# Pacing of the embedding-row gathers on the GpSimd queue in the DLRM tower kernel

A Trainium2 kernel in raw Bass, reviewed for correctness before it was run.

## The reference

~~~python
import numpy as np
import jax
import jax.numpy as jnp
def _softmax(x, axis=-1):
    return jax.nn.softmax(x, axis=axis)
def _gelu(x):
    return jax.nn.gelu(x, approximate=True)
def _silu(x):
    return jax.nn.silu(x)
def _sigmoid(x):
    return jax.nn.sigmoid(x)
def _layernorm(x, axis=-1, eps=1e-05):
    m = jnp.mean(x, axis=axis, keepdims=True)
    v = jnp.var(x, axis=axis, keepdims=True)
    return (x - m) / jnp.sqrt(v + eps)
def _scatter_add(tgt, idx, src, axis=0):
    return tgt.at[idx].add(src)
def _segment_sum(src, seg, n):
    return jax.ops.segment_sum(src, seg, n)
kernel_name = 'mk_dlrm_tower_d1_rec_r8_cc8c44'
def setup_inputs(seed: int=0):
    np.random.seed(seed)
    _w = jnp.asarray
    def _rec_inputs():
        import jax
        import jax.numpy as jnp
        _tk = jax.random.key(seed)
        dense_ctx = jax.random.normal(jax.random.fold_in(_tk, 190), (512, 16), jnp.float32)
        ids = jnp.stack([jax.random.randint(jax.random.fold_in(_tk, 200 + f), (512,), 0, v, jnp.int32) for f, v in enumerate([125000, 12500, 12500, 1250, 1000, 1250, 1000, 1000, 1000, 1250, 1250, 1000, 1000, 1250, 1250, 1000, 1250, 12500, 1250, 1250, 1000, 1000, 1250, 12500, 12500, 12500, 12500])], axis=1)
        tbl_0 = 0.05 * jax.random.normal(jax.random.fold_in(_tk, 500 + 0), (125000, 128), jnp.float32)
        tbl_1 = 0.05 * jax.random.normal(jax.random.fold_in(_tk, 500 + 1), (12500, 128), jnp.float32)
        tbl_2 = 0.05 * jax.random.normal(jax.random.fold_in(_tk, 500 + 2), (12500, 128), jnp.float32)
        tbl_3 = 0.05 * jax.random.normal(jax.random.fold_in(_tk, 500 + 3), (1250, 128), jnp.float32)
        tbl_4 = 0.05 * jax.random.normal(jax.random.fold_in(_tk, 500 + 4), (1000, 128), jnp.float32)
        tbl_5 = 0.05 * jax.random.normal(jax.random.fold_in(_tk, 500 + 5), (1250, 128), jnp.float32)
        tbl_6 = 0.05 * jax.random.normal(jax.random.fold_in(_tk, 500 + 6), (1000, 128), jnp.float32)
        tbl_7 = 0.05 * jax.random.normal(jax.random.fold_in(_tk, 500 + 7), (1000, 128), jnp.float32)
        tbl_8 = 0.05 * jax.random.normal(jax.random.fold_in(_tk, 500 + 8), (1000, 128), jnp.float32)
        tbl_9 = 0.05 * jax.random.normal(jax.random.fold_in(_tk, 500 + 9), (1250, 128), jnp.float32)
        tbl_10 = 0.05 * jax.random.normal(jax.random.fold_in(_tk, 500 + 10), (1250, 128), jnp.float32)
        tbl_11 = 0.05 * jax.random.normal(jax.random.fold_in(_tk, 500 + 11), (1000, 128), jnp.float32)
        tbl_12 = 0.05 * jax.random.normal(jax.random.fold_in(_tk, 500 + 12), (1000, 128), jnp.float32)
        tbl_13 = 0.05 * jax.random.normal(jax.random.fold_in(_tk, 500 + 13), (1250, 128), jnp.float32)
        tbl_14 = 0.05 * jax.random.normal(jax.random.fold_in(_tk, 500 + 14), (1250, 128), jnp.float32)
        tbl_15 = 0.05 * jax.random.normal(jax.random.fold_in(_tk, 500 + 15), (1000, 128), jnp.float32)
        tbl_16 = 0.05 * jax.random.normal(jax.random.fold_in(_tk, 500 + 16), (1250, 128), jnp.float32)
        tbl_17 = 0.05 * jax.random.normal(jax.random.fold_in(_tk, 500 + 17), (12500, 128), jnp.float32)
        tbl_18 = 0.05 * jax.random.normal(jax.random.fold_in(_tk, 500 + 18), (1250, 128), jnp.float32)
        tbl_19 = 0.05 * jax.random.normal(jax.random.fold_in(_tk, 500 + 19), (1250, 128), jnp.float32)
        tbl_20 = 0.05 * jax.random.normal(jax.random.fold_in(_tk, 500 + 20), (1000, 128), jnp.float32)
        tbl_21 = 0.05 * jax.random.normal(jax.random.fold_in(_tk, 500 + 21), (1000, 128), jnp.float32)
        tbl_22 = 0.05 * jax.random.normal(jax.random.fold_in(_tk, 500 + 22), (1250, 128), jnp.float32)
        tbl_23 = 0.05 * jax.random.normal(jax.random.fold_in(_tk, 500 + 23), (12500, 128), jnp.float32)
        tbl_24 = 0.05 * jax.random.normal(jax.random.fold_in(_tk, 500 + 24), (12500, 128), jnp.float32)
        tbl_25 = 0.05 * jax.random.normal(jax.random.fold_in(_tk, 500 + 25), (12500, 128), jnp.float32)
        tbl_26 = 0.05 * jax.random.normal(jax.random.fold_in(_tk, 500 + 26), (12500, 128), jnp.float32)
        _rk = jax.random.fold_in(_tk, 7)
        W_top1 = 0.0521996 * jax.random.normal(jax.random.fold_in(_tk, 801), (367, 512), jnp.float32)
        W_top2 = 0.0441942 * jax.random.normal(jax.random.fold_in(_tk, 802), (512, 256), jnp.float32)
        W_top3 = 0.0625 * jax.random.normal(jax.random.fold_in(_tk, 803), (256, 1), jnp.float32)
        b_top1 = jnp.zeros((512,), jnp.float32)
        b_top2 = jnp.zeros((256,), jnp.float32)
        return (dense_ctx, ids, tbl_0, tbl_1, tbl_2, tbl_3, tbl_4, tbl_5, tbl_6, tbl_7, tbl_8, tbl_9, tbl_10, tbl_11, tbl_12, tbl_13, tbl_14, tbl_15, tbl_16, tbl_17, tbl_18, tbl_19, tbl_20, tbl_21, tbl_22, tbl_23, tbl_24, tbl_25, tbl_26, W_top1, b_top1, W_top2, b_top2, W_top3)
    dense_ctx, ids, tbl_0, tbl_1, tbl_2, tbl_3, tbl_4, tbl_5, tbl_6, tbl_7, tbl_8, tbl_9, tbl_10, tbl_11, tbl_12, tbl_13, tbl_14, tbl_15, tbl_16, tbl_17, tbl_18, tbl_19, tbl_20, tbl_21, tbl_22, tbl_23, tbl_24, tbl_25, tbl_26, W_top1, b_top1, W_top2, b_top2, W_top3 = _rec_inputs()
    def _L0_rec_setup():
        import jax, jax.numpy as jnp
        import numpy as np
        def _tri_indices(num_feas):
            return np.array([i * num_feas + j for j in range(1, num_feas) for i in range(j)], dtype=np.int32)
        key = jax.random.key(seed)
        batch, num_feas, embed_dim = (2048, 27, 128)
        inputs = jax.random.normal(key, (batch, num_feas, embed_dim), dtype=jnp.float32)
        return {'inputs': inputs, 'num_feas': num_feas}
    _L0_rec_all = _L0_rec_setup()
    _L0_rec_in = {k: v for k, v in _L0_rec_all.items() if k in ()}
    del _L0_rec_all
    return {'dense_ctx': dense_ctx, 'ids': ids, 'tbl_0': tbl_0, 'tbl_1': tbl_1, 'tbl_2': tbl_2, 'tbl_3': tbl_3, 'tbl_4': tbl_4, 'tbl_5': tbl_5, 'tbl_6': tbl_6, 'tbl_7': tbl_7, 'tbl_8': tbl_8, 'tbl_9': tbl_9, 'tbl_10': tbl_10, 'tbl_11': tbl_11, 'tbl_12': tbl_12, 'tbl_13': tbl_13, 'tbl_14': tbl_14, 'tbl_15': tbl_15, 'tbl_16': tbl_16, 'tbl_17': tbl_17, 'tbl_18': tbl_18, 'tbl_19': tbl_19, 'tbl_20': tbl_20, 'tbl_21': tbl_21, 'tbl_22': tbl_22, 'tbl_23': tbl_23, 'tbl_24': tbl_24, 'tbl_25': tbl_25, 'tbl_26': tbl_26, 'W_top1': W_top1, 'b_top1': b_top1, 'W_top2': W_top2, 'b_top2': b_top2, 'W_top3': W_top3}
def reference(dense_ctx, ids, tbl_0, tbl_1, tbl_2, tbl_3, tbl_4, tbl_5, tbl_6, tbl_7, tbl_8, tbl_9, tbl_10, tbl_11, tbl_12, tbl_13, tbl_14, tbl_15, tbl_16, tbl_17, tbl_18, tbl_19, tbl_20, tbl_21, tbl_22, tbl_23, tbl_24, tbl_25, tbl_26, W_top1, b_top1, W_top2, b_top2, W_top3):
    import jax
    import jax.numpy as jnp
    def _L0_rec_ref(inputs, num_feas):
        import jax, jax.numpy as jnp
        import numpy as np
        def _tri_indices(num_feas):
            return np.array([i * num_feas + j for j in range(1, num_feas) for i in range(j)], dtype=np.int32)
        dot = jnp.einsum('bnd,bmd->bnm', inputs, inputs)
        idx = jnp.asarray(_tri_indices(num_feas))
        flat = dot.reshape(inputs.shape[0], num_feas * num_feas)
        return flat[:, idx]
    e = jnp.stack([tbl_0[ids[:, 0]], tbl_1[ids[:, 1]], tbl_2[ids[:, 2]], tbl_3[ids[:, 3]], tbl_4[ids[:, 4]], tbl_5[ids[:, 5]], tbl_6[ids[:, 6]], tbl_7[ids[:, 7]], tbl_8[ids[:, 8]], tbl_9[ids[:, 9]], tbl_10[ids[:, 10]], tbl_11[ids[:, 11]], tbl_12[ids[:, 12]], tbl_13[ids[:, 13]], tbl_14[ids[:, 14]], tbl_15[ids[:, 15]], tbl_16[ids[:, 16]], tbl_17[ids[:, 17]], tbl_18[ids[:, 18]], tbl_19[ids[:, 19]], tbl_20[ids[:, 20]], tbl_21[ids[:, 21]], tbl_22[ids[:, 22]], tbl_23[ids[:, 23]], tbl_24[ids[:, 24]], tbl_25[ids[:, 25]], tbl_26[ids[:, 26]]], axis=1)
    z = _L0_rec_ref(e, 27)
    z = z.reshape(z.shape[0], -1)
    h = jnp.concatenate([z, dense_ctx], axis=1)
    h = jnp.maximum(h @ W_top1 + b_top1, 0.0)
    h = jnp.maximum(h @ W_top2 + b_top2, 0.0)
    y = h @ W_top3
    return y
_drawn_inputs = setup_inputs
def setup_inputs(seed=0):
    import zlib
    import numpy as np
    out = dict(_drawn_inputs(seed))
    spreads = {'b_top1': (0.0, 0.1), 'b_top2': (0.0, 0.1)}
    factors = {}
    for name, (base, spread) in spreads.items():
        noise = np.random.default_rng([zlib.crc32(name.encode()), seed]).standard_normal(out[name].shape)
        drawn = base * np.exp(spread * noise) if base else spread * noise
        out[name] = jnp.asarray(drawn.astype(out[name].dtype))
    for name, factor in factors.items():
        out[name] = (out[name] * factor).astype(out[name].dtype)
    return out
~~~

## The kernel before

This version passed the check below.

~~~python
from contextlib import ExitStack
import numpy as np
import concourse.bass as bass
from concourse import mybir
F32 = mybir.dt.float32
F32R = mybir.dt.float32r
I32 = mybir.dt.int32
ALU = mybir.AluOpType
ACT = mybir.ActivationFunctionType
P = 128
QUAD = 32
QUADS = P // QUAD
LOOKED_UP_TABLES = [4, 6, 3, 7, 8, 5, 11, 12, 9, 15, 20, 10, 21]
PLACES = [f for f in range(27) if f not in LOOKED_UP_TABLES] + LOOKED_UP_TABLES
LOOKED_UP = [*range(27 - len(LOOKED_UP_TABLES), 27)]
ROWS_K = 125
def runs(features):
    out = []
    for n, f in enumerate(features):
        if out and out[-1][1] + out[-1][2] == f:
            out[-1][2] += 1
        else:
            out.append([n, f, 1])
    return out
SLOTS = 7
MOVED_SLOTS = 3
K_SLOTS = SLOTS - MOVED_SLOTS
SHORT = QUADS * MOVED_SLOTS - 2
GAP = QUAD - SHORT
def laid_w1(W1, pair_rows):
    n_out, CTX_ROWS = W1.shape[1], (W1.shape[0] - len(pair_rows)) // 2
    laid = np.zeros((P, K_SLOTS, n_out), W1.dtype)
    row = 0
    for j in range(1, len(PLACES)):
        a, q = divmod(j + 1, QUADS)
        at = QUAD * q + (GAP if a < MOVED_SLOTS else 0)
        laid[at:at + j, a if a < MOVED_SLOTS else a - MOVED_SLOTS] = W1[pair_rows[row:row + j]]
        row += j
    for q in range(2):
        laid[QUAD * q + GAP:QUAD * q + GAP + CTX_ROWS, 0] = W1[row:row + CTX_ROWS]
        row += CTX_ROWS
    return laid.reshape(P, -1)
def build_tower(nc, ids, ids_looked_up, dense_ctx_t, tables, W1, b1, W2, b2, W3, out):
    batch, FEATS = ids.shape
    D = tables[0].shape[1]
    TILES = batch // P
    CTX = dense_ctx_t.shape[0]
    H1, H2 = W2.shape
    H1C, H2C = H1 // P, H2 // P
    assert SLOTS == (FEATS - 1 + 1) // QUADS + 1
    UNMOVED = K_SLOTS - 1
    assert QUADS * 2 * MOVED_SLOTS - 2 <= GAP
    FIRST_SLOT = [1, 1, 0, 0]
    CTX_ROWS = CTX // 2
    assert CTX_ROWS <= SHORT
    gathered_features = [f for f in range(FEATS) if f not in LOOKED_UP]
    FGROUPS = [gathered_features[n:n + 4] for n in range(0, len(gathered_features), 4)]
    NFG = len(FGROUPS)
    def group(t, g):
        return FGROUPS[g]
    def rows_gathered(t, g):
        return 16 * sum(len(group(i, g)) for i in range(t + 1))
    NK = len(LOOKED_UP)
    assert NFG == 4
    CHS = [tables[f].shape[0] // ROWS_K for f in LOOKED_UP]
    SIZES = sorted(set(CHS))
    SPRAY = 120
    EMB_RING = 3
    AFTER_LOOKUPS = [0, 1, 2, 3, 5, 6, 7, 9, 10, 11, 13]
    AFTER_UNITS = [3, 5, 7, 8, 10]
    RING = 3
    EARLY = 2
    WARM = 5
    DVE_CHS = [ch - 1 for ch in CHS]
    SG = QUADS
    UNITG = 8
    UNITS = P // (SG * UNITG)
    WIDTH = SG * (FEATS - 1)
    ROWS = QUAD * (SG - 1) + FEATS - 1
    with ExitStack() as ctx:
        def sb(name, shape, dt=F32):
            return ctx.enter_context(nc.sbuf_tensor(name, shape, dt))
        def pb(name, shape):
            return ctx.enter_context(nc.psum_tensor(name, shape, F32))
        def sem(name):
            return ctx.enter_context(nc.semaphore(name))
        ids_sb = sb("ids_sb", [P, TILES, FEATS], I32)
        emb = sb("emb", [P, EMB_RING, sum(map(len, FGROUPS)), D])
        embT = sb("embT", [P, TILES, P, QUAD])
        table = sb("table", [P, RING, SIZES[-1], D])
        id_rows_r = sb("id_rows_r", [P, batch], F32R)
        pick = sb("pick", [P, NK, P], F32R)
        idrel = sb("idrel", [P, 2, batch])
        hi = sb("hi", [P, 2, SIZES[-1], D], F32R)
        lo = sb("lo", [P, 2, SIZES[-1], D], F32R)
        onehot = sb("onehot", [P, 2, SIZES[-1] * batch], F32R)
        base_i = sb("base_i", [P, 2], I32)
        base_f = sb("base_f", [P, 2])
        pairs = sb("pairs", [P, 2, SLOTS, P])
        w1_sb = sb("w1_sb", [P, K_SLOTS, H1])
        w2_sb = sb("w2_sb", [P, H1C, H2])
        w3_sb = sb("w3_sb", [P, H2C])
        b1_sb = sb("b1_sb", [P, H1C])
        b2_sb = sb("b2_sb", [P, H2C])
        h1T = sb("h1T", [P, 2, H1C, P])
        h2T = sb("h2T", [P, 2, H2C, P])
        y_sb = sb("y_sb", [P, TILES])
        ident = sb("ident", [P, P])
        blank = sb("blank", [P, P])
        warm = sb("warm", [P, 1])
        chunk = sb("chunk", [P, 2])
        near = sb("near", [P, batch])
        id_rows = near[:, :].bitcast(I32)
        tr_ps = pb("tr_ps", [P, 2, 4, P])
        gram_ps = pb("gram_ps", [P, 2, UNITG, P])
        acc = pb("acc", [P, 2, 4 * P])
        ids_loaded = sem("ids_loaded")
        first_part_loaded = sem("first_part_loaded")
        table_loaded = [sem(f"table_loaded{r}") for r in range(RING)]
        gathered = [sem(f"gathered{g}") for g in range(NFG)]
        pads_zeroed = sem("pads_zeroed")
        blank_ready = sem("blank_ready")
        ident_zero = sem("ident_zero")
        ident_ready = sem("ident_ready")
        base_i_ready = sem("base_i_ready")
        base_f_ready = sem("base_f_ready")
        idrel_ready = sem("idrel_ready")
        near_ready = sem("near_ready")
        chunk_ready = sem("chunk_ready")
        weights_loaded = sem("weights_loaded")
        w1_loaded = sem("w1_loaded")
        onehot_by_dve = sem("onehot_by_dve")
        onehot_by_act = sem("onehot_by_act")
        id_rows_loaded = sem("id_rows_loaded")
        id_rows_zeroed = sem("id_rows_zeroed")
        id_rows_ready = sem("id_rows_ready")
        pick_ready = sem("pick_ready")
        ids_spread = sem("ids_spread")
        hi_ready = sem("hi_ready")
        lo_ready = sem("lo_ready")
        looked_up = sem("looked_up")
        vectors_out = sem("vectors_out")
        transposed = sem("transposed")
        embT_by = [sem("embT_by_dve"), sem("embT_by_act")]
        gram_done = sem("gram_done")
        pairs_by_dve = sem("pairs_by_dve")
        pairs_by_act = sem("pairs_by_act")
        rows_moved = [sem("rows_moved0"), sem("rows_moved1")]
        pairs_zeroed = sem("pairs_zeroed")
        ctx_loaded = sem("ctx_loaded")
        h1_done = sem("h1_done")
        relu1_by_act = sem("relu1_by_act")
        relu1_by_dve = sem("relu1_by_dve")
        h2_done = sem("h2_done")
        relu2_by_act = sem("relu2_by_act")
        relu2_by_dve = sem("relu2_by_dve")
        y_done = sem("y_done")
        y_copied = sem("y_copied")
        stored = sem("stored")
        ORDER = [(t, g) for t in range(TILES) for g in range(NFG)]
        AT_LOOKUP = {2: ORDER[0], 3: ORDER[1], 4: ORDER[2], 5: ORDER[3], 7: ORDER[4], 8: ORDER[5], 9: ORDER[6], 11: ORDER[7], 12: ORDER[8]}
        def tr(t, groups):
            return [("transposes", t, g) for g in groups if (t, g) in ORDER[len(AT_LOOKUP):]]
        STEPS = tr(0, range(NFG)) + tr(1, range(NFG)) + [("gram", 0, n) for n in range(UNITS)]
        for t in range(1, TILES - 1):
            STEPS += [("gram", t, 0), ("gram", t, 1)] + tr(t + 1, [0]) + [("gram", t, 2), ("h1", t - 1, None)]
            STEPS += tr(t + 1, [1]) + [("h2", t - 1, None)]
            STEPS += [("gram half 0", t, 3)] + tr(t + 1, [2]) + [("y", t - 1, None)]
            STEPS += tr(t + 1, [3]) + [("gram half 1", t, 3)]
        t = TILES - 1
        STEPS += [("gram", t, u) for u in range(UNITS)]
        STEPS += [("h1", t - 1, None), ("h1 unmoved slot", t, None), ("h2", t - 1, None), ("h1", t, None),
                  ("y", t - 1, None), ("h2", t, None), ("y", t, None)]
        MOVES = QUADS
        def parts(k):
            return [slice(0, CHS[k] // 2), slice(CHS[k] // 2, CHS[k])] if k < EARLY else [slice(0, CHS[k])]
        def parts_to(k):
            return k + min(k, EARLY)
        def one_hot(k, c):
            return onehot[0:ROWS_K, k % 2, batch * c:batch * (c + 1)]
        def spread_ps(k):
            return gram_ps[:, k % 2, 0:4, :].rearrange("p u c -> p (u c)")[:, 0:batch]
        def own(k):
            n = SIZES.index(CHS[k])
            return slice(n, n + 1)
        def tr_index(t, g):
            return t * NFG + g
        LAST = TILES - 1
        def h1_ps(t, n):
            return acc[:, n // 2, P * (n % 2):P * (n % 2 + 1)] if t < LAST else gram_ps[:, n // 2, 4 * (n % 2), :]
        def h2_ps(t, m):
            return tr_ps[:, m, 0, :] if t == LAST - 1 else acc[:, m, 2 * P:3 * P]
        def y_ps(t):
            return acc[:, 0, 3 * P + t:3 * P + t + 1] if t < LAST - 1 else gram_ps[:, 0, 0, t:t + 1]
        def h1_read(t, n):
            return H1C * t + (n + 1 if t == LAST else 2 * (n // 2 + 1))
        block = ctx.enter_context(nc.Block())
        @block.sync
        def _(sp):
            def load_table(k):
                f, r = LOOKED_UP[k], k % RING
                if k >= RING:
                    sp.wait_ge(lo_ready, parts_to(k - RING + 1))
                src = tables[f].rearrange("(p c) d -> p c d", c=CHS[k])
                for n, c in enumerate(parts(k) if k == 0 else [slice(0, CHS[k])]):
                    landed = first_part_loaded if k == 0 and n == 0 else table_loaded[r]
                    sp.dma_start(table[0:SPRAY, r, c, :], src[0:SPRAY, c, :]).then_inc(landed, 16)
                    sp.dma_start(table[SPRAY:ROWS_K, r, c, :], src[SPRAY:, c, :]).then_inc(landed, 16)
            sp.dma_start(ids_sb[:, :, :], ids.rearrange("(p t) f -> p t f", t=TILES)).then_inc(ids_loaded, 16)
            for k in range(RING):
                load_table(k)
            def load_context(t):
                for q in range(2):
                    sp.dma_start(pairs[QUAD * q:QUAD * q + CTX_ROWS, t % 2, 0, :],
                                 dense_ctx_t[CTX_ROWS * q:CTX_ROWS * (q + 1), t, :]).then_inc(ctx_loaded, 16)
            sp.dma_start(b1_sb[:, :], b1).then_inc(weights_loaded, 16)
            sp.dma_start(b2_sb[:, :], b2).then_inc(weights_loaded, 16)
            sp.dma_start(w3_sb[:, :], W3).then_inc(weights_loaded, 16)
            for k in range(RING, NK):
                load_table(k)
            sp.dma_start(w1_sb[:, :, :], W1.rearrange("p (a n) -> p a n", a=K_SLOTS)).then_inc(w1_loaded, 16)
            sp.dma_start(w2_sb[:, :, :], W2.rearrange("(c k) n -> k c n", k=P)).then_inc(weights_loaded, 16)
            sp.wait_ge(pairs_zeroed, 1)
            load_context(0)
            load_context(1)
            for t in range(TILES):
                sp.wait_ge(pairs_by_dve, UNITS * (t + 1))
                sp.wait_ge(pairs_by_act, UNITS * (t + 1))
                sp.wait_ge(ctx_loaded, 16 * 2 * min(t + 2, TILES))
                for q in range(QUADS):
                    sp.dma_start(pairs[QUAD * q + GAP:QUAD * (q + 1), t % 2, MOVED_SLOTS:2 * MOVED_SLOTS, :],
                                 pairs[QUAD * q:QUAD * q + SHORT, t % 2, 0:MOVED_SLOTS, :]).then_inc(rows_moved[t % 2], 16)
                if t + 2 < TILES:
                    sp.wait_ge(rows_moved[t % 2], 16 * MOVES * (t // 2 + 1))
                    load_context(t + 2)
            sp.wait_ge(y_copied, 2)
            sp.dma_start(out.rearrange("(p t) o -> p (t o)", t=TILES), y_sb[:, :]).then_inc(stored, 16)
            sp.wait_ge(stored, 16)
        @block.gpsimd
        def _(pool):
            for n, ch in enumerate(SIZES):
                nc.gpsimd.iota(base_i[:, n:n + 1], pattern=[[0, 1]], base=0,
                               channel_multiplier=-ch).then_inc(base_i_ready, 1)
            nc.gpsimd.memset(ident[:, :], 0.0).then_inc(ident_zero, 1)
            pool.wait_ge(ident_zero, 1)
            nc.gpsimd.affine_select(out=ident[:, :], in_=ident[:, :], compare_op=ALU.not_equal, fill=1.0,
                                    base=0, pattern=[[-1, P]], channel_multiplier=1).then_inc(ident_ready, 1)
            nc.gpsimd.memset(embT[:, 0:TILES // 2, :, FEATS:QUAD], 0.0).then_inc(pads_zeroed, 1)
            pool.wait_ge(ids_loaded, 16)
            for t in range(TILES):
                for g in range(NFG):
                    if t > 0:
                        pool.wait_ge(gathered[g], rows_gathered(t - 1, g))
                    if t >= EMB_RING:
                        pool.wait_ge(transposed, tr_index(t - EMB_RING, g) + 1)
                    n = tr_index(t, g)
                    if 0 < n < len(AFTER_LOOKUPS):
                        pool.wait_ge(looked_up, AFTER_LOOKUPS[n])
                    elif n > 0:
                        pool.wait_ge(gram_done, AFTER_UNITS[n - len(AFTER_LOOKUPS)])
                    for f in group(t, g):
                        pool.indirect_dma_start(emb[:, t % EMB_RING, gathered_features.index(f), :], None, tables[f],
                                                bass.IndirectOffsetOnAxis(ids_sb[:, t, f:f + 1], 0),
                                                ).then_inc(gathered[g], 16)
        @block.tensor
        def _(pe):
            def transposes(t, g):
                n = tr_index(t, g)
                pe.wait_ge(gathered[g], rows_gathered(t, g))
                if n >= 2:
                    pe.wait_ge(embT_by[n % 2], n // 2)
                first = sum(map(len, FGROUPS[:g]))
                for k in range(len(group(t, g))):
                    last = nc.tensor.transpose(tr_ps[:, n % 2, k, :], emb[:, t % EMB_RING, first + k, :], ident[:, :])
                last.then_inc(transposed, 1)
            def spread_ids(k):
                if k >= 2:
                    pe.wait_ge(idrel_ready, k - 1)
                nc.tensor.matmul(spread_ps(k), pick[:, k, :], id_rows_r[:, :],
                                 start=True, stop=True).then_inc(ids_spread, 1)
            def look_up(k):
                b = k % 2
                if k >= 2:
                    pe.wait_ge(vectors_out, k - 1)
                for c in range(CHS[k]):
                    for n, part in enumerate(parts(k)):
                        if c == part.start:
                            pe.wait_ge(hi_ready, parts_to(k) + n + 1)
                    if c < DVE_CHS[k]:
                        pe.wait_ge(onehot_by_dve, sum(DVE_CHS[:k]) + c + 1)
                    else:
                        pe.wait_ge(onehot_by_act, k + 1)
                    nc.tensor.matmul(acc[:, b, 0:batch], hi[0:ROWS_K, b, c, :], one_hot(k, c),
                                     start=(c == 0), stop=False)
                for c in range(CHS[k]):
                    for n, part in enumerate(parts(k)):
                        if c == part.start:
                            pe.wait_ge(lo_ready, parts_to(k) + n + 1)
                    last = nc.tensor.matmul(acc[:, b, 0:batch], lo[0:ROWS_K, b, c, :], one_hot(k, c),
                                            start=False, stop=(c == CHS[k] - 1))
                last.then_inc(looked_up, 1)
            def gram(t, n, groups):
                if t == 0 and n == 0:
                    pe.wait_ge(vectors_out, NK)
                    pe.wait_ge(pads_zeroed, 2)
                if n == 0:
                    count = tr_index(t + 1, 0)
                    pe.wait_ge(embT_by[0], -(-count // 2))
                    pe.wait_ge(embT_by[1], count // 2)
                u = UNITS * t + n
                if u >= 2:
                    pe.wait_ge(pairs_by_dve, u - 1)
                    pe.wait_ge(pairs_by_act, u - 1)
                vectors = embT[:, t, :, :].rearrange("d p f -> d (p f)")
                for g in groups:
                    p0 = SG * (UNITG * n + g)
                    last = nc.tensor.matmul(gram_ps[0:ROWS, u % 2, g, 0:WIDTH], vectors[:, QUAD * p0:QUAD * p0 + ROWS],
                                            embT[:, t, p0:p0 + SG, 1:FEATS], start=True, stop=True)
                if g == UNITG - 1:
                    last.then_inc(gram_done, 1)
            def h1(t, slots):
                pe.wait_ge(pairs_by_dve, UNITS * (t + 1))
                pe.wait_ge(pairs_by_act, UNITS * (t + 1))
                pe.wait_ge(w1_loaded, 16)
                for n in range(H1C):
                    for a in slots:
                        if n == 0 and a == 0:
                            pe.wait_ge(rows_moved[t % 2], 16 * MOVES * (t // 2 + 1))
                        last = nc.tensor.matmul(h1_ps(t, n),
                                                w1_sb[:, a, P * n:P * (n + 1)], pairs[:, t % 2, a + MOVED_SLOTS, :],
                                                start=(a == UNMOVED), stop=(a == UNMOVED - 1))
                    if a == UNMOVED - 1:
                        last.then_inc(h1_done, 1)
            def h2(t):
                pe.wait_ge(weights_loaded, 16 * 4)
                if t == LAST:
                    pe.wait_ge(relu1_by_act, 2 * t)
                    pe.wait_ge(relu1_by_dve, 2 * t)
                if t < LAST - 1:
                    pe.wait_ge(relu1_by_act, 2 * t + 2)
                for m in range(H2C):
                    for c in range(H1C):
                        if m == 0:
                            pe.wait_ge(relu1_by_act if c < 2 else relu1_by_dve, 2 * t + c % 2 + 1)
                        last = nc.tensor.matmul(h2_ps(t, m), w2_sb[:, c, P * m:P * (m + 1)], h1T[:, t % 2, c, :],
                                                start=(c == 0), stop=(c == H1C - 1))
                    last.then_inc(h2_done, 1)
            def y(t):
                if t == LAST - 1:
                    pe.wait_ge(relu1_by_act, 2 * TILES)
                for m in range(H2C):
                    pe.wait_ge((relu2_by_act, relu2_by_dve)[m], t + 1)
                    last = nc.tensor.matmul(y_ps(t), h2T[:, t % 2, m, :], w3_sb[:, m:m + 1],
                                            start=(m == 0), stop=(m == H2C - 1))
                last.then_inc(y_done, 1)
            pe.wait_ge(blank_ready, 1)
            for _ in range(WARM):
                nc.tensor.matmul(tr_ps[:, 1, 0, :], blank[:, :], blank[:, :], start=True, stop=True)
            pe.wait_ge(ident_ready, 1)
            pe.wait_ge(pick_ready, 1)
            pe.wait_ge(id_rows_ready, 1)
            spread_ids(0)
            spread_ids(1)
            for k in range(NK):
                if k in AT_LOOKUP:
                    transposes(*AT_LOOKUP[k])
                look_up(k)
                if k + 2 < NK:
                    spread_ids(k + 2)
            for kind, t, arg in STEPS:
                if kind == "transposes":
                    transposes(t, arg)
                elif kind == "gram":
                    gram(t, arg, range(UNITG))
                elif kind == "gram half 0":
                    gram(t, arg, range(UNITG // 2))
                elif kind == "gram half 1":
                    gram(t, arg, range(UNITG // 2, UNITG))
                elif kind == "h1 unmoved slot":
                    h1(t, [UNMOVED])
                elif kind == "h1":
                    h1(t, range(UNMOVED) if t == LAST else [UNMOVED, *range(UNMOVED)])
                elif kind == "h2":
                    h2(t)
                elif kind == "y":
                    y(t)
        def move_pairs(copy, t, n, s):
            view = gram_ps[QUAD * s:QUAD * s + FEATS - 1, (UNITS * t + n) % 2, :, :]
            c0 = (P // SG) * s + UNITG * n
            for q in range(QUADS):
                a = FIRST_SLOT[q]
                col = (FEATS - 1) * s + QUADS * a + q - 2
                src = view[:, :, col:col + QUADS * (SLOTS - 1 - a) + 1:QUADS]
                last = copy(pairs[QUAD * q:QUAD * q + FEATS - 1, t % 2, a:SLOTS, c0:c0 + UNITG],
                            src.rearrange("r g a -> r a g"))
            return last
        def move_vectors(copy, t, g):
            for k, f, n in runs(group(t, g)):
                last = copy(embT[:, t, :, f:f + n],
                            tr_ps[:, tr_index(t, g) % 2, k:k + n, :].rearrange("d f p -> d p f"))
            return last
        @block.vector
        def _(dve):
            def transposes(t, g):
                if tr_index(t, g) % 2 == 0:
                    dve.wait_ge(transposed, tr_index(t, g) + 1)
                    move_vectors(nc.vector.tensor_copy, t, g).then_inc(embT_by[0], 1)
            nc.vector.memset(blank[:, :], 0.0).then_inc(blank_ready, 1)
            for n, ch in enumerate(SIZES):
                nc.vector.memset(chunk[:, n:n + 1], -float(ch - 1)).then_inc(chunk_ready, 1)
            nc.vector.memset(id_rows_r[:, :].bitcast(F32), 0.0).then_inc(id_rows_zeroed, 1)
            dve.wait_ge(base_i_ready, 2)
            nc.vector.tensor_copy(base_f[:, :], base_i[:, :]).then_inc(base_f_ready, 1)
            dve.wait_ge(ident_ready, 1)
            nc.vector.tensor_copy(pick[:, :, :], ident[:, 0:NK].unsqueeze(2).broadcast_to([P, NK, P])).then_inc(pick_ready, 1)
            dve.wait_ge(id_rows_loaded, 16)
            dve.wait_ge(id_rows_zeroed, 1)
            nc.vector.tensor_copy(id_rows_r[0:NK, :], id_rows[0:NK]).then_inc(id_rows_ready, 1)
            nc.vector.memset(pairs[:, :, 0, :], 0.0)
            nc.vector.memset(pairs[:, :, SLOTS - 1, :], 0.0).then_inc(pairs_zeroed, 1)
            nc.vector.memset(embT[:, TILES // 2:, :, FEATS:QUAD], 0.0).then_inc(pads_zeroed, 1)
            for k in range(NK):
                r, b = k % RING, k % 2
                dve.wait_ge(idrel_ready, k + 1)
                if k >= 2:
                    dve.wait_ge(looked_up, k - 1)
                for c in range(DVE_CHS[k]):
                    nc.vector.tensor_scalar(one_hot(k, c), idrel[0:ROWS_K, b, 0:batch], float(c), None,
                                            ALU.is_equal).then_inc(onehot_by_dve, 1)
                for n, c in enumerate(parts(k)):
                    dve.wait_ge(hi_ready, parts_to(k) + n + 1)
                    nc.vector.tensor_tensor(lo[0:ROWS_K, b, c, :], table[0:ROWS_K, r, c, :], hi[0:ROWS_K, b, c, :],
                                            ALU.subtract).then_inc(lo_ready, 1)
                if k - 1 in AT_LOOKUP:
                    transposes(*AT_LOOKUP[k - 1])
            if NK - 1 in AT_LOOKUP:
                transposes(*AT_LOOKUP[NK - 1])
            for kind, t, arg in STEPS:
                if kind == "transposes":
                    transposes(t, arg)
                elif kind in ("gram", "gram half 1"):
                    if t >= 2 and arg == 0:
                        dve.wait_ge(h1_done, H1C * (t - 1))
                    dve.wait_ge(gram_done, UNITS * t + arg + 1)
                    for s in (0, 1):
                        last = move_pairs(nc.vector.tensor_copy, t, arg, s)
                    last.then_inc(pairs_by_dve, 1)
                elif kind == "h1":
                    dve.wait_ge(weights_loaded, 16 * 4)
                    for n in (2, 3):
                        dve.wait_ge(h1_done, h1_read(t, n))
                        nc.vector.tensor_scalar(h1T[:, t % 2, n, :], h1_ps(t, n), b1_sb[:, n:n + 1], 0.0,
                                                ALU.add, ALU.max).then_inc(relu1_by_dve, 1)
                elif kind == "h2":
                    dve.wait_ge(h2_done, 2 * t + 2)
                    nc.vector.tensor_scalar(h2T[:, t % 2, 1, :], h2_ps(t, 1), b2_sb[:, 1:2], 0.0,
                                            ALU.add, ALU.max).then_inc(relu2_by_dve, 1)
            dve.wait_ge(y_done, TILES)
            nc.vector.tensor_copy(y_sb[:, LAST - 1:TILES], gram_ps[:, 0, 0, LAST - 1:TILES]).then_inc(y_copied, 1)
        @block.scalar
        def _(act):
            def transposes(t, g):
                if tr_index(t, g) % 2 == 1:
                    act.wait_ge(transposed, tr_index(t, g) + 1)
                    move_vectors(nc.scalar.copy, t, g).then_inc(embT_by[1], 1)
            def vectors(k):
                act.wait_ge(looked_up, k + 1)
                nc.scalar.copy(embT[:, :, :, LOOKED_UP[k]],
                               acc[:, k % 2, 0:batch].rearrange("d (t p) -> d t p", p=P)).then_inc(vectors_out, 1)
            act.dma_start(id_rows[0:NK], ids_looked_up).then_inc(id_rows_loaded, 16)
            act.wait_ge(chunk_ready, 2)
            nc.scalar.activation(warm[:, :], chunk[:, 0:1], ACT.Square)
            act.wait_ge(base_f_ready, 1)
            for k in range(NK):
                r, b = k % RING, k % 2
                act.wait_ge(ids_spread, k + 1)
                if k >= 2:
                    act.wait_ge(looked_up, k - 1)
                nc.scalar.activation(idrel[0:ROWS_K, b, 0:batch], spread_ps(k)[0:ROWS_K, :],
                                     ACT.Identity, bias=base_f[0:ROWS_K, own(k)]).then_inc(idrel_ready, 1)
                for n, c in enumerate(parts(k)):
                    if k == 0 and n == 0:
                        act.wait_ge(first_part_loaded, 16 * 2)
                    else:
                        act.wait_ge(table_loaded[r], 16 * 2 * (k // RING + 1))
                    nc.scalar.copy(hi[0:ROWS_K, b, c, :], table[0:ROWS_K, r, c, :]).then_inc(hi_ready, 1)
                act.wait_ge(idrel_ready, k + 1)
                nc.scalar.activation(near[0:ROWS_K, 0:batch], idrel[0:ROWS_K, b, 0:batch], ACT.Square,
                                     bias=chunk[0:ROWS_K, own(k)]).then_inc(near_ready, 1)
                act.wait_ge(near_ready, k + 1)
                nc.scalar.activation(one_hot(k, CHS[k] - 1), near[0:ROWS_K, 0:batch], ACT.Relu,
                                     bias=1.0, scale=-1.0).then_inc(onehot_by_act, 1)
                if k >= 1:
                    vectors(k - 1)
                if k - 1 in AT_LOOKUP:
                    transposes(*AT_LOOKUP[k - 1])
            if NK - 1 in AT_LOOKUP:
                transposes(*AT_LOOKUP[NK - 1])
            vectors(NK - 1)
            for kind, t, arg in STEPS:
                if kind == "transposes":
                    transposes(t, arg)
                elif kind in ("gram", "gram half 1"):
                    if t >= 2 and arg == 0:
                        act.wait_ge(h1_done, H1C * (t - 1))
                    act.wait_ge(gram_done, UNITS * t + arg + 1)
                    for s in (2, 3):
                        last = move_pairs(nc.scalar.copy, t, arg, s)
                    last.then_inc(pairs_by_act, 1)
                elif kind == "h1":
                    act.wait_ge(weights_loaded, 16 * 4)
                    for n in (0, 1):
                        act.wait_ge(h1_done, h1_read(t, n))
                        nc.scalar.activation(h1T[:, t % 2, n, :], h1_ps(t, n), ACT.Relu,
                                             bias=b1_sb[:, n:n + 1]).then_inc(relu1_by_act, 1)
                elif kind == "h2":
                    act.wait_ge(h2_done, 2 * t + 1)
                    nc.scalar.activation(h2T[:, t % 2, 0, :], h2_ps(t, 0), ACT.Relu,
                                         bias=b2_sb[:, 0:1]).then_inc(relu2_by_act, 1)
            act.wait_ge(y_done, LAST - 1)
            nc.scalar.copy(y_sb[:, 0:LAST - 1], acc[:, 0, 3 * P:3 * P + LAST - 1]).then_inc(y_copied, 1)
def kernel(**inputs):
    import numpy as np
    import concourse.bacc as bacc
    from concourse.bass_utils import run_bass_kernel_spmd
    ids, ctx = inputs["ids"][:, PLACES], inputs["dense_ctx"]
    tiles = ids.shape[0] // P
    by_group = ids.reshape(QUADS, P // QUADS, tiles, -1).transpose(1, 0, 2, 3).reshape(P, tiles, -1)
    places = [(PLACES[i], PLACES[j]) for j in range(len(PLACES)) for i in range(j)]
    pair_rows = [max(ij) * (max(ij) - 1) // 2 + min(ij) for ij in places]
    laid = {
        "ids": by_group.reshape(ids.shape),
        "ids_looked_up": by_group[:, :, LOOKED_UP].transpose(2, 1, 0).reshape(-1, ids.shape[0]),
        "ctx_t": ctx.reshape(P, tiles, -1).transpose(2, 1, 0),
        "W1": laid_w1(inputs["W_top1"], pair_rows),
        "b1": inputs["b_top1"].reshape(-1, P).T,
        "W2": inputs["W_top2"],
        "b2": inputs["b_top2"].reshape(-1, P).T,
        "W3": inputs["W_top3"].reshape(-1, P).T,
    }
    feats = ids.shape[1]
    for f in range(feats):
        laid[f"tbl_{f}"] = inputs[f"tbl_{PLACES[f]}"]
    nc = bacc.Bacc("TRN2", target_bir_lowering=False, num_devices=1)
    arrays, aps = {}, {}
    for name, a in laid.items():
        a = np.ascontiguousarray(a)
        arrays[f"in_{name}"] = a
        aps[name] = nc.dram_tensor(f"in_{name}", a.shape, mybir.dt.from_np(a.dtype), kind="ExternalInput").ap()
    out = nc.dram_tensor("out_y", (ids.shape[0], 1), F32, kind="ExternalOutput").ap()
    build_tower(nc, aps["ids"], aps["ids_looked_up"], aps["ctx_t"], [aps[f"tbl_{f}"] for f in range(feats)],
                aps["W1"], aps["b1"], aps["W2"], aps["b2"], aps["W3"], out)
    r = run_bass_kernel_spmd(nc, [arrays], core_ids=[0])
    return r.results[0]["out_y"]
~~~

## The change

The change replaces the hand-tuned schedule that started each group of indirect gathers after a given lookup or gram unit. Gathers are now paced by their own completion: before issuing one, GpSimd waits for the gather two places back, so about two stay in flight. This drops the tables `AFTER_LOOKUPS` and `AFTER_UNITS` and lets rows arrive as early as the queue allows, without flooding the DMA engines while lookup tables load. The waits that protect the `emb` ring are kept.

~~~diff
--- before.py
+++ after.py
@@ -65,10 +65,8 @@
     CHS = [tables[f].shape[0] // ROWS_K for f in LOOKED_UP]
     SIZES = sorted(set(CHS))
     SPRAY = 120
     EMB_RING = 3
-    AFTER_LOOKUPS = [0, 1, 2, 3, 5, 6, 7, 9, 10, 11, 13]
-    AFTER_UNITS = [3, 5, 7, 8, 10]
     RING = 3
     EARLY = 2
     WARM = 5
     DVE_CHS = [ch - 1 for ch in CHS]
@@ -246,20 +244,20 @@
             nc.gpsimd.affine_select(out=ident[:, :], in_=ident[:, :], compare_op=ALU.not_equal, fill=1.0,
                                     base=0, pattern=[[-1, P]], channel_multiplier=1).then_inc(ident_ready, 1)
             nc.gpsimd.memset(embT[:, 0:TILES // 2, :, FEATS:QUAD], 0.0).then_inc(pads_zeroed, 1)
             pool.wait_ge(ids_loaded, 16)
+            issued = []
             for t in range(TILES):
                 for g in range(NFG):
                     if t > 0:
                         pool.wait_ge(gathered[g], rows_gathered(t - 1, g))
                     if t >= EMB_RING:
                         pool.wait_ge(transposed, tr_index(t - EMB_RING, g) + 1)
-                    n = tr_index(t, g)
-                    if 0 < n < len(AFTER_LOOKUPS):
-                        pool.wait_ge(looked_up, AFTER_LOOKUPS[n])
-                    elif n > 0:
-                        pool.wait_ge(gram_done, AFTER_UNITS[n - len(AFTER_LOOKUPS)])
                     for f in group(t, g):
+                        issued.append(g)
+                        if len(issued) > 2:
+                            before = issued[:-2]
+                            pool.wait_ge(gathered[before[-1]], 16 * before.count(before[-1]))
                         pool.indirect_dma_start(emb[:, t % EMB_RING, gathered_features.index(f), :], None, tables[f],
                                                 bass.IndirectOffsetOnAxis(ids_sb[:, t, f:f + 1], 0),
                                                 ).then_inc(gathered[g], 16)
         @block.tensor
~~~

## The check

The check is the build for the chip, then a run in the instruction-level simulator with its race detector on. The run must end, and the outputs must be finite and agree with the reference within bounds. The ways it can end:

A. it passes
B. a data race: two accesses to the same memory (SBUF, PSUM or DRAM) that nothing orders, a PSUM bank conflict among them
C. a semaphore race: a wait that different increments can meet, or an increment or clear that is not ordered with a wait and can change what the wait sees
D. deadlock or hang: instructions wait on each other for ever, whether the build finds the cycle, the simulator stops, or the run times out
E. NaN or inf turns up in an output or on the way
F. wrong values: finite, but they differ from the reference by more than the check allows
G. a read of memory that was never written or still holds another tile's data, or an access out of bounds
H. the build refuses the kernel: no space, an operand or instruction that the hardware rules do not allow, or a check of the builder such as low-precision accumulation
I. the chip stops the program with an error

## The review, before the run

**Sizes.** There are 4 tiles and 14 gathered features in groups of 4, 4, 4 and 2. That gives 56 gathers, each adding 16 to one of four semaphores `gathered[g]`.

**Did the removed waits protect data?** The waits on `looked_up` and `gram_done` guarded no buffer that a gather touches.
- A gather writes `emb[:, t % EMB_RING, ...]` and reads `ids_sb` and a table in DRAM.
- Tiles 0 to 2 use fresh ring slots. Tile 3 reuses slot 0 after `pool.wait_ge(transposed, tr_index(t - EMB_RING, g) + 1)`. PE runs the transposes in `ORDER`, so that count covers the right group.
- `ids_sb` is covered by `pool.wait_ge(ids_loaded, 16)`. No data race found.

**PE's read of `emb`.** `pe.wait_ge(gathered[g], rows_gathered(t, g))` asks for the full total of every gather on that semaphore up to tile t. Tile t+1 cannot add to it early, because `pool.wait_ge(gathered[g], rows_gathered(t - 1, g))` precedes its first issue. This wait stays unambiguous, so the transposed values are right.

**Deadlock.** Each new wait names gathers already issued on the queue, and its count never exceeds what they deliver. The wait on `transposed` for tile 3 needs only tile 0's work. No cycle.

**The new pacing wait.** `issued.append(g)` comes first, so `issued[:-2]` drops the current gather and the one before it. The wait then asks for `16 * before.count(before[-1])`. The dropped predecessor has been issued and usually shares the semaphore.
- Third gather of group 0: `issued = [0, 0, 0]` and `before = [0]`, so the wait is `gathered[0] >= 16`. Gathers 1 and 2 are both in flight and together can bring 32.
- Fourth gather: the wait is 32, with gathers 2 and 3 possibly unfinished and 48 as the ceiling.
- First gather of group 1: the wait is `gathered[0] >= 48`, with the fourth gather of group 0 outstanding.
- Second gather of group 1: the wait is 64, which is the full total and is sound.
- Third gather of group 1: the wait is `gathered[1] >= 16` with two in flight. The pattern repeats in every group of four.
- First gather of tile 1: the wait is `gathered[3] >= 16`, with both gathers of group 3 issued.

A partial count with two DMAs on one semaphore does not identify which one finished. The Trainium skill's page "DMA: Bandwidth & Descriptors" says that engines post their increments independently and that DMAs on one queue are not ordered in completion. It warns that two in-flight DMAs on one semaphore can meet such a threshold together, and advises one semaphore per in-flight slot. Sixteen can therefore come from gather 1 or from a mixture.

The consequence for values is nil, since no `emb` read relies on this wait. A detector that checks semaphores still has a wait that different increments can meet, at the third gather of the kernel.

**How the old code avoids this.** Every DMA wait in it asks for all increments issued on its semaphore up to the transfer it needs, and nothing more is issued on that semaphore until they have arrived.
- `first_part_loaded` is split from `table_loaded`.
- `rows_moved` is split by parity.
- `ctx_loaded` is waited to its full issued total.
- The wait on `rows_gathered(t - 1, g)` before reissue has no other job.

The new loop is the only place that waits for a proper part of what is in flight.

**Checked and safe.**
- Shapes and offsets of the gathers are unchanged.
- The `before` list is never empty when indexed, because `len(issued) > 2`.
- PSUM banks, weight layout, numerics and padding are untouched.
- No name of the deleted lists is left in use.

**Least trust:** `pool.wait_ge(gathered[before[-1]], 16 * before.count(before[-1]))`. The kernel passes only if the detector takes gathers on one GpSimd queue as completing in order.

Chances: A 14%, B 3%, C 78%, D 2%, E 0.5%, F 0.5%, G 0.5%, H 1%, I 0.5%.

Forecast: C

## The result

The version failed with a semaphore race.

~~~text
SemaphoreRace: Pool (I-157) waits for semaphore $105 gathered0 >= 16, which can be met by Pool (I-151) (incremented it to 16) and also by Pool (I-154) (incremented it to 32): on hardware the wait may pass after either.
~~~

## The repair

A later version passed the same check. Against the failing version:

~~~diff
--- before.py
+++ after.py
@@ -245,18 +245,16 @@
                                     base=0, pattern=[[-1, P]], channel_multiplier=1).then_inc(ident_ready, 1)
             nc.gpsimd.memset(embT[:, 0:TILES // 2, :, FEATS:QUAD], 0.0).then_inc(pads_zeroed, 1)
             pool.wait_ge(ids_loaded, 16)
-            issued = []
             for t in range(TILES):
                 for g in range(NFG):
                     if t > 0:
                         pool.wait_ge(gathered[g], rows_gathered(t - 1, g))
                     if t >= EMB_RING:
                         pool.wait_ge(transposed, tr_index(t - EMB_RING, g) + 1)
+                    if tr_index(t, g) > 0:
+                        before = ORDER[tr_index(t, g) - 1]
+                        pool.wait_ge(gathered[before[1]], rows_gathered(*before))
                     for f in group(t, g):
-                        issued.append(g)
-                        if len(issued) > 2:
-                            before = issued[:-2]
-                            pool.wait_ge(gathered[before[-1]], 16 * before.count(before[-1]))
                         pool.indirect_dma_start(emb[:, t % EMB_RING, gathered_features.index(f), :], None, tables[f],
                                                 bass.IndirectOffsetOnAxis(ids_sb[:, t, f:f + 1], 0),
                                                 ).then_inc(gathered[g], 16)
~~~

## Which parts matter

Each of these was run through the same check:

- only the part of the repair at lines 255 to 259 (from `for f in group(t, g):`) of the failing version: passed the check

## Why

**The fault.** Two gathers in flight share one semaphore, and the pacing loop waits for a part of their joint total:

- `issued.append(g)`
- `before = issued[:-2]`
- `pool.wait_ge(gathered[before[-1]], 16 * before.count(before[-1]))`

The aim is that the gather two places back has finished. But `gathered[g]` belongs to a group of up to four gathers, and each adds 16 to it. The count does not say which gather supplied the 16.

**The arithmetic of the message.** The first two gathers of tile 0, group 0 are issued without a wait, because `len(issued) > 2` is false.

At the third gather `issued` is `[0, 0, 0]` and `before` is `[0]`, so the wait is `gathered[0]` at 16. This is the only Pool wait for 16 on that semaphore, since `rows_gathered(t - 1, g)` asks for 64 or more on it. So the wait that the tool names at I-157 is the third gather's. I-151, which brings the count to 16, is the first gather. I-154, which brings it to 32, is the second.

Nothing makes the second gather start after the first has finished. If a mixture of the two gathers' per-engine increments brings the count to 16, the wait passes with the first still in flight. The message reports the ambiguity as "which can be met by" both.

By the code, the same shape returns:

- The fourth gather waits for 32 with 48 issued.
- The first gather of group 1 waits for 48 with 64 issued.

The printed message names only the first case.

**The repair.** The change at lines 255 to 259, run alone, passed the check. That range begins at `for f in group(t, g):`, the line before which the new block is inserted, and ends with the deleted `append` and conditional wait, so it appears to take in the new block as well as those deletions. The run therefore does not show what the deletions do without the block. By the code, the deletions remove the fault because the ambiguous wait no longer exists.

This is a cure of the semaphore fault, not a silencing. Correctness never rested on that wait. PE reads `emb` only after `pe.wait_ge(gathered[g], rows_gathered(t, g))`, a full total. Reuse of a ring slot rests on the wait on `transposed`.

With the deletions and no new block, the pacing would be gone as well. The remaining `rows_gathered(t - 1, g)` wait would hold a group until the same group of the previous tile is complete.

**The other lines.** Deleting `issued = []` is tidying. The new block, `before = ORDER[tr_index(t, g) - 1]` with `pool.wait_ge(gathered[before[1]], rows_gathered(*before))`, is not what removes the ambiguous wait, and no run shows whether the check passes without it. It restores pacing by whole groups. When it is reached, every increment issued so far on that semaphore is included in its count, so only completion of all of them can meet it. It also makes the older `rows_gathered(t - 1, g)` wait redundant, because each group is now waited for before the next one is issued.

The new block added on top of the old per-gather wait was not run. By the code it would leave the fault, since the first three gathers of group 0 come before any group boundary.

**Not settled.** No run shows the speed of any version, or whether group pacing is better or worse than the old schedule.

## On a chip

The ambiguity is real on a chip: the skill's page "DMA: Bandwidth & Descriptors" says a threshold on a semaphore shared by two DMAs in flight can be met by a mixture of their per-engine increments. By the code the harm stops at pacing, with more gathers in flight than two, because every read and reuse of `emb` rests on other waits. No chip run is shown.

## The review in hindsight

The review was right in cause and letter. The deciding step was to put numbers into the third trip: "`issued = [0, 0, 0]` and `before = [0]`, so the wait is `gathered[0] >= 16`. Gathers 1 and 2 are both in flight and together can bring 32." The tool's message gives the same semaphore, the same threshold and the same two values, 16 and 32.

It also kept apart two questions that are easily merged. One is whether a value depends on the wait, and it does not. The other is whether the wait can be met in more than one way, and it can. Closing the first did not lead it to close the second.

Its remaining doubt was whether the detector treats gathers on one GpSimd queue as completing in order. The message answers that: it counts both as able to meet the wait. The comparison with the older DMA waits also holds in substance: each asks for the full total issued on its semaphore up to the transfer it needs, and nothing more is issued on that semaphore until that total has arrived.

## What to carry to other kernels

When a DMA wait is added only to limit how many transfers are in flight, compare its threshold with everything already issued on that semaphore. If that total is more than the threshold and more than one of those transfers may still be unfinished, the wait does not name one of them, even on a single queue. Wait for the full issued total, with nothing more issued on that semaphore until it arrives, or give each slot in flight its own semaphore. Do this check even when no data depends on the wait, because the race detector rejected this one all the same.
